# A change to a kernel

A Trainium2 kernel in raw Bass for eight cores. Each change is traced through the code before it is run; then its result is given, and at the end why.

## The inputs

From the reference program:

~~~python
kernel_name = 'mk_adj_resnorm_d1_adj_r2_a68433'
_drawn_inputs = setup_inputs
def setup_inputs(seed: int=0):
    np.random.seed(seed)
    _w = jnp.asarray
    def _rec_inputs():
        import jax
        import jax.numpy as jnp
        _gk = jax.random.key(seed)
        x = 7.22e-05 + 1 * jax.random.normal(jax.random.fold_in(_gk, 1), (3327, 512), jnp.float32)
        _w = (1.0 + jnp.arange(3327, dtype=jnp.float32)) ** (-0.5)
        _w = _w / _w.mean()
        _pij = jnp.clip(0.00480914 * _w[:, None] * _w[None, :], 0.0, 1.0)
        _a = jax.random.uniform(jax.random.fold_in(_gk, 2), (3327, 3327)) < _pij
        adj = _a.astype(jnp.int32)
        return (x, adj)
    x, adj = _rec_inputs()
    def _L0_gnn_setup():
        import jax, jax.numpy as jnp
        import numpy as np
        N, D, O = (4096, 512, 512)
        key = jax.random.key(seed)
        ks = jax.random.split(key, 6)
        s = 1.0 / np.sqrt(D)
        x = jax.random.normal(ks[0], (N, D), dtype=jnp.float32)
        adj = jax.random.randint(ks[1], (N, N), 0, 2, dtype=jnp.int32)
        Wf = jax.random.normal(ks[2], (D, D), dtype=jnp.float32) * s
        Wg = jax.random.normal(ks[3], (D, D), dtype=jnp.float32) * s
        W = jax.random.normal(ks[4], (D, O), dtype=jnp.float32) * s
        bf = jnp.zeros((D,), dtype=jnp.float32)
        bg = jnp.zeros((D,), dtype=jnp.float32)
        bW = jnp.zeros((O,), dtype=jnp.float32)
        return {'x': x, 'adj': adj, 'Wf': Wf, 'bf': bf, 'Wg': Wg, 'bg': bg, 'W': W, 'bW': bW}
    _L0_gnn_all = _L0_gnn_setup()
    _L0_gnn_in = {k: v for k, v in _L0_gnn_all.items() if k in ('Wf', 'bf', 'Wg', 'bg', 'W', 'bW')}
    del _L0_gnn_all
    return {'x': x, 'adj': adj, 'L0_gnn_Wf': _L0_gnn_in['Wf'], 'L0_gnn_bf': _L0_gnn_in['bf'], 'L0_gnn_Wg': _L0_gnn_in['Wg'], 'L0_gnn_bg': _L0_gnn_in['bg'], 'L0_gnn_W': _L0_gnn_in['W'], 'L0_gnn_bW': _L0_gnn_in['bW']}
def setup_inputs(seed=0):
    import zlib
    import numpy as np
    out = dict(_drawn_inputs(seed))
    spreads = {'L0_gnn_bf': (0.0, 0.1), 'L0_gnn_bg': (0.0, 0.46), 'L0_gnn_bW': (0.0, 0.1)}
    factors = {}
    for name, (base, spread) in spreads.items():
        noise = np.random.default_rng([zlib.crc32(name.encode()), seed]).standard_normal(out[name].shape)
        drawn = base * np.exp(spread * noise) if base else spread * noise
        out[name] = jnp.asarray(drawn.astype(out[name].dtype))
    for name, factor in factors.items():
        out[name] = (out[name] * factor).astype(out[name].dtype)
    return out
~~~

## The kernel

This version passes the check below. Parts that the changes do not touch are left out, as marked.

~~~python
from contextlib import ExitStack
import concourse.bass as bass
from concourse import mybir
ALU = mybir.AluOpType
ACT = mybir.ActivationFunctionType
AX = mybir.AxisListType
F32 = mybir.dt.float32
F16 = mybir.dt.float16
BF16 = mybir.dt.bfloat16
I32 = mybir.dt.int32
RED_MAX = bass.bass_isa.ReduceOp.max
NCORES = 8
P = 128
EPS = 1e-5
TOP = 14
PSCALE = float(2 ** TOP)
MASKED = float(2.0 ** 126)
PAD_BIAS = -1e30
LEAST_MAX = float(2.0 ** -30)
EXPONENT_BITS = 0x7F800000
HALF_BIAS = float(127 << 22)
SCALE_BITS = float((TOP + 2 * 127) << 23)
def gnn_kernel(nc, xq, xT, x_nat, adjT, x_rows, Wf, bf_cols, WgT, bg_cols, W, bW, out):
    KC, NQ = xq.shape[1:]
    T, D = x_nat.shape[1:]
    HQ = NQ // 2
    QT = HQ // 2
    ROWS = [min(P, NQ - i * P) for i in range(-(-NQ // P))]
    NR = len(ROWS)
    NPAIR = T // 2
    assert NQ == 4 * QT and NR == 4 and ROWS[-1] < P and T % 2 == 0 and KC * P == D
    SUM_GROWTH = 2.0 ** -12
    assert T * P < 2 ** 12
# ... lines 34 to 39 stand in the diff
    END_GROUPS = (4, 2, 2)
    END_TILES = sum(END_GROUPS)
    START_TILES = 12
    TAIL_TILES = 4
    Y_CUT = D // 2
    WARM_UP = 6
    HALVES = ((0, HQ), (HQ, NQ))
    FULL = (T - END_TILES) // 2
    units = [(2 * p, 2, 0, NQ) for p in range(FULL)]
# ... lines 49 to 55 left out
    soft += [(a, 2, 0, NQ) for a in range(START_TILES, T, 2)]
# ... lines 57 to 61 left out
    with ExitStack() as ctx:
        def sb(name, shape, dt):
            return ctx.enter_context(nc.sbuf_tensor(name, shape, dt))
        def sem(name):
            return ctx.enter_context(nc.semaphore(name))
# ... lines 67 to 74 stand in the diff
        att = S[:, :, :].rearrange("p t n -> p (t n)").bitcast(F16).rearrange("p (t h s n) -> p t h s n", t=T, h=2, s=2)
        adj_t = sb("adj_t", [P, ADJ_RING, 2, NQ], I32)
        sign = sb("sign", [P, SIGN_RING, 2 * NQ], BF16)
        v32 = sb("v32", [P, V_RING, 2, D], F32)
        qs = sb("qs", [P, 2, KC, NQ], F16)
        nb = sb("nb", [P, NQ], F32)
        top = sb("top", [P, 2, NQ], F32)
        total = sb("total", [P, 2, NQ], F32)
        row = sb("row", [P, NQ], F32)
        fold = sb("fold", [P, 2, HQ], F32)
        m_all = sb("m_all", [P, NQ], F32)
        ident = sb("ident", [P, P], F32)
        ones = sb("ones", [P, P], F32)
# ... lines 88 to 90 left out
        Wf_s = in_S(0, KC, D)
        WgT_s = in_S(KC * D, KC, D)
        xq_s = in_S(2 * KC * D, KC, NQ)
        f32 = in_S(2 * KC * D + KC * NQ, KC, NQ)
        fbg = in_S(2 * KC * D + 2 * KC * NQ, 1, NQ)[:, 0, :]
        xs_flat = xs[:, 0:2 * FULL, :, :].rearrange("p t s d -> p (t s d)").bitcast(F32)
        E_SIZE = 2 * NQ
        E = xs_flat[:, 0:E_RING * E_SIZE].rearrange("p (r n) -> p r n", r=E_RING)
        W_AT = E_RING * E_SIZE
        W_n = xs_flat[:, W_AT:W_AT + KC * D].rearrange("p (c d) -> p c d", c=KC)
        Ws = xs_flat[:, W_AT + KC * D:W_AT + 2 * KC * D].bitcast(F16).rearrange("p (s c d) -> p s c d", s=2, c=KC)
        Y_AT = W_AT + 2 * KC * D
        y = xs_flat[:, Y_AT:Y_AT + NR * D].rearrange("p (h d) -> p h d", h=NR)
        bWs = xs_flat[:, Y_AT + NR * D:Y_AT + (NR + 1) * D]
        u_s = qs
        Y_PARTS = [(i, 0, D, bank) for i, bank in enumerate((0, 1, 4))] + [(3, 0, Y_CUT, 5), (3, Y_CUT, D, 2)]
        bf_c = sb("bf_c", [P, KC], F32)
        bg_c = sb("bg_c", [P, KC], F32)
# ... lines 109 to 120 stand in the diff
        table_loaded = sb("table_loaded", [P, 1], F32)
        top_col = sb("top_col", [P, NQ // QT], F32)
        fin = sb("fin", [P, 6, NR], F32)
        RECIPROCAL, FACTOR, VARIANCE, RSTD, MINUS_MEAN, SHIFT = range(6)
        bn6 = sb("bn6", [P, len(Y_PARTS), 6], F32)
        bn2 = sb("bn2", [P, NR, 2], F32)
        ps = ctx.enter_context(nc.psum_tensor("ps", [P, 8, 512], F32))
        F_BANK, Q_BANK, NB_BANK = 0, 4, 0
        U_BANKS, SUM_BANK = (2, 3, 6, 7), 5
        TURN_BANK, MAX_BANK = (6, 4), (7, 5)
        f_in = [sem(f"f_in{k}") for k in range(KC)]
        wf0_in = [sem(f"wf0_in{h}") for h in range(2)]
        wg_in = [sem(f"wg_in{k}") for k in range(KC)]
        biases_in, w_in, bW_in, y_in = sem("biases_in"), sem("w_in"), sem("bW_in"), sem("y_in")
        x_in = [sem(f"x_in{n}") for n in range(NX)]
        adj_in = [sem(f"adj_in{n}") for n in range(ADJ_RING)]
        v_in = [sem(f"v_in{n}") for n in range(V_RING)]
# ... lines 138 to 147 stand in the diff
        v_scaled, v_hi, v_lo_early, v_lo = sem("v_scaled"), sem("v_hi"), sem("v_lo_early"), sem("v_lo")
        scores_done, evacuated, sign_ready, masked = (sem("scores_done"), sem("evacuated"), sem("sign_ready"),
                                                      sem("masked"))
        topped, folded, row_top, turned = sem("topped"), sem("folded"), sem("row_top"), sem("turned")
        col_ready, spread, m_ready = sem("col_ready"), sem("spread"), sem("m_ready")
        lowered, lowered_early, exp_done = sem("lowered"), sem("lowered_early"), sem("exp_done")
        att_hi, att_lo = sem("att_hi"), sem("att_lo")
        summed, row_total, sum_done, factor_ready = sem("summed"), sem("row_total"), sem("sum_done"), sem("factor_ready")
        W_hi, W_lo, u_done, u_hi, u_lo = sem("W_hi"), sem("W_lo"), sem("u_done"), sem("u_hi"), sem("u_lo")
        y_biased, y_done, y_ready = sem("y_biased"), sem("y_done"), sem("y_ready")
# ... lines 158 to 167 stand in the diff
            return len([end for end in GROUP_PAIRS if end <= pair])
        def stats_of(g):
            a, b = XGROUPS[g]
            return (X_STAT + a if g else X0_STAT), X_STAT + b
        def slot_of(u):
            a, n, lo, hi = units[u]
            bank = 2 * ((u + 1) % SLOTS)
            flat = ps[:, bank:bank + 2, :].rearrange("p b n -> p (b n)")
            return flat.rearrange("p (t n) -> p t n", t=1024 // (512 if hi - lo == NQ else 256))[:, 0:n, 0:hi - lo]
# ... lines 177 to 182 left out
        def spread_over(vec, unit):
            a, n, lo, hi = unit
            return vec[:, lo:hi].unsqueeze(1).to_broadcast([P, n, hi - lo])
# ... lines 186 to 191 left out
        def adj_slot(pair):
            return (pair - NPAIR) % ADJ_RING
# ... lines 194 to 206 left out
        def _(sp):
# ... lines 208 to 211 left out
            for k in range(KC):
                sp.dma_start(WgT_s[:, k, :], WgT[:, k, :]).then_inc(wg_in[k], 16)
# ... lines 214 to 219 left out
            for n, (a, b) in enumerate(XPIECES):
                if n == NX - 2:
                    load_adj(0)
                    load_adj(1)
                sp.dma_start(x_all[:, a:b, :], xT[:, a:b, :]).then_inc(x_in[n], 16)
# ... lines 225 to 231 left out
            for pair in range(ADJ_RING, NPAIR):
# ... lines 233 to 237 left out
            sp.dma_start(W_n, W).then_inc(w_in, 16)
            for i, n in enumerate(ROWS):
                sp.dma_start(y[0:n, i, :], x_rows[i * P:i * P + n, :]).then_inc(y_in, 16)
            sp.dma_start(bWs, bW.rearrange("(a d) -> a d", a=1).to_broadcast([P, D])).then_inc(bW_in, 16)
            for pair in range(V_RING + V_EARLY, NPAIR):
# ... lines 243 to 247 left out
        @block.gpsimd
        def _(pool):
            nc.gpsimd.memset(ident[:, :], 0.0).then_inc(ident_zeroed, 1)
            pool.wait_ge(ident_zeroed, 1)
            nc.gpsimd.affine_select(out=ident[:, :], in_=ident[:, :], compare_op=ALU.not_equal, fill=1.0, base=0,
# ... lines 253 to 287 stand in the diff
                nc.gpsimd.tensor_tensor(V[:, tiles, 1, :], v32[:, pair % V_RING, :, :], V[:, tiles, 0, :],
                                        ALU.subtract).then_inc(v_lo_early, 1)
            pool.wait_ge(m_ready, 1)
            for n in POOL_LOWERS:
                lower(nc.gpsimd, n).then_inc(lowered_early, 1)
            for n, unit in enumerate(soft):
                a, _, lo, hi = unit
                e = ring(E, n % E_RING, unit)
                pool.wait_ge(exp_done, n + 1)
                if a == 0:
                    nc.gpsimd.tensor_copy(total[:, :, lo:hi], e).then_inc(summed, 1)
                else:
                    pool.wait_ge(summed, n)
# ... lines 301 to 307 stand in the diff
                                    ALU.add).then_inc(y_biased, 1)
            short = slice(0, ROWS[-1])
            nc.gpsimd.tensor_tensor(y[short, NR - 1, :], y[short, NR - 1, :], bWs[short, :], ALU.add).then_inc(y_biased, 1)
            for i, n in enumerate(ROWS):
                pool.wait_ge(variance_ready, i + 1)
                nc.gpsimd.tensor_tensor(fin[0:n, RSTD, i:i + 1], fin[0:n, VARIANCE, i:i + 1], neg_half[0:n, :],
                                        ALU.pow).then_inc(rstd_ready, 1)
                if i < NR - 1:
                    pool.wait_ge(rstd_ready, i + 1)
                    nc.gpsimd.tensor_tensor(fin[:, SHIFT, i:i + 1], fin[:, MINUS_MEAN, i:i + 1],
                                            fin[:, RSTD, i:i + 1], ALU.mult).then_inc(shift_ready, 1)
        @block.scalar
        def _(act):
            for h in range(2):
                columns = slice(h * D // 2, (h + 1) * D // 2)
                act.dma_start(Wf_s[:, 0, columns], Wf[:, 0, columns]).then_inc(wf0_in[h], 16)
            act.dma_start(bf_c[:, :], bf_cols).then_inc(biases_in, 16)
# ... lines 325 to 328 left out
            def x_scale(pair):
                act.wait_ge(x_scaled, group_of(pair) + 1)
                tiles = slice(2 * pair, 2 * pair + 2)
                nc.scalar.activation(x_all[:, tiles, :], x_all[:, tiles, :], ACT.Copy,
                                     scale=col(sX[group_of(pair)])).then_inc(xs_scaled, 1)
            def x_high(pair):
                act.wait_ge(xs_scaled, pair + 1)
                tiles = slice(2 * pair, 2 * pair + 2)
                nc.scalar.copy(xs[:, tiles, 0, :], x_all[:, tiles, :]).then_inc(xs_hi, 1)
            def x_split(pair):
                x_scale(pair)
                x_high(pair)
            def x_bound(n):
                a, b = XPIECES[n]
                act.wait_ge(x_in[n], 16)
                first = (a - XPIECES[ACT_PIECES][0]) * D
                nc.scalar.activation(spare[:, first:first + (b - a) * D], x_all[:, a:b, :].rearrange("p t d -> p (t d)"),
                                     ACT.Square, accum_out=stats[:, X_STAT + n:X_STAT + n + 1]).then_inc(x_bounds, 1)
            def v_split(pair):
# ... lines 348 to 351 left out
                if pair < V_EARLY:
                    nc.scalar.activation(x, x, ACT.Copy, scale=col(sV)).then_inc(v_scaled, 1)
                    act.wait_ge(v_scaled, pair + 1)
                    nc.scalar.copy(hi, x).then_inc(v_hi, 1)
                else:
                    nc.scalar.activation(hi, x, ACT.Copy, scale=col(sV)).then_inc(v_hi, 1)
# ... lines 358 to 368 left out
            def copy_max(h):
                act.wait_ge(spread, h + 1)
                lo, hi = HALVES[h]
                nc.scalar.copy(m_all[:, lo:hi], ps[:, MAX_BANK[h], 0:HQ]).then_inc(m_ready, 1)
            def f_bias(m):
# ... lines 374 to 398 stand in the diff
            for n in range(ACT_PIECES, NX):
                x_bound(n)
            act.wait_ge(x_bounds, NX - ACT_PIECES)
            next_v, next_x = 0, GROUP_PAIRS[1]
            for u in range(2, NU):
                for _ in range(2 if u in X_TWICE else 1):
                    if next_x < NPAIR:
                        x_split(next_x)
# ... lines 407 to 413 left out
            def soften(n):
# ... lines 415 to 421 left out
                if a + tiles < T:
                    last = nc.scalar.activation(e, s, ACT.Exp)
                else:
                    nc.scalar.activation(e[:, 0:tiles - 1, :], s[:, 0:tiles - 1, :], ACT.Exp)
                    last = nc.scalar.activation(e[:, tiles - 1, :], s[:, tiles - 1, :], ACT.Exp, bias=pad_bias[:, :])
                last.then_inc(exp_done, 1)
                act.wait_ge(exp_done, n + 1)
                nc.scalar.activation(weights(unit, 0), halved(e, unit), ACT.Copy, scale=PSCALE).then_inc(att_hi, 1)
# ... lines 430 to 434 left out
            for n in range(SPLIT_SOFT, NS):
                soften(n)
                if n >= V_SOFT and next_v < NPAIR:
# ... lines 438 to 440 left out
            nc.scalar.activation(Ws[:, 0, :, :], W_n, ACT.Copy, scale=col(sW)).then_inc(W_hi, 1)
            for c in range(KC):
                act.wait_ge(u_done, c + 1)
                nc.scalar.activation(u_s[:, 0, c, :], ps[:, U_BANKS[c], 0:NQ], ACT.Copy,
                                     scale=SUM_GROWTH / PSCALE).then_inc(u_hi, 1)
            for i in range(NR - 1):
                act.wait_ge(shift_ready, i + 1)
                nc.scalar.activation(y[:, i, :], y[:, i, :], ACT.Identity, bias=fin[:, SHIFT, i:i + 1],
                                     scale=fin[:, RSTD, i:i + 1]).then_inc(out_ready, 1)
        @block.vector
        def _(dve):
            links = [0]
            def link(ins):
                links[0] += 1
                ins.then_inc(prep, 1)
                dve.wait_ge(prep, links[0])
            def amax(k, src):
                return nc.vector.tensor_reduce(stats[:, k:k + 1], src, AX.X if len(src.shape) == 2 else AX.XY, ALU.max,
# ... lines 459 to 472 stand in the diff
                return amax(X_STAT + n, x_all[:, a:b, :])
            def v_low(pair):
                dve.wait_ge(v_hi, pair + 1)
                tiles = slice(2 * pair, 2 * pair + 2)
                nc.vector.scalar_tensor_tensor(V[:, tiles, 1, :], v32[:, pair % V_RING, :, :], col(sV),
# ... lines 478 to 501 stand in the diff
            for k in range(KC):
                dve.wait_ge(f_in[k], 32 if k else 16)
                amax(XQ_STAT + k, xq_s[:, k, :])
                if k == 0:
                    for h in range(2):
# ... lines 507 to 554 stand in the diff
            for k in range(1, KC):
# ... lines 556 to 564 stand in the diff
                nc.vector.scalar_tensor_tensor(tiles_of(S, unit), slot_of(u), col(kX[group_of(unit[0] // 2)]),
                                               spread_over(nb, unit), ALU.mult, ALU.max).then_inc(evacuated, 1)
            def mask(u):
                unit = units[u]
                dve.wait_ge(evacuated, u + 1)
                dve.wait_ge(sign_ready, u + 1)
                nc.vector.scalar_tensor_tensor(tiles_of(S, unit), ring(sign, u % SIGN_RING, unit), MASKED, tiles_of(S, unit),
                                               ALU.mult, ALU.min).then_inc(masked, 1)
            tops = [0]
            def raise_top(u):
                a, n, lo, hi = units[u]
                dve.wait_ge(masked, u + 1)
                for b in range(a, a + n, 2):
                    if u == 0:
                        nc.vector.tensor_copy(top[:, :, lo:hi], S[:, b:b + 2, lo:hi]).then_inc(topped, 1)
                    else:
                        dve.wait_ge(topped, tops[0])
                        nc.vector.tensor_tensor(top[:, :, lo:hi], top[:, :, lo:hi], S[:, b:b + 2, lo:hi],
                                                ALU.max).then_inc(topped, 1)
                    tops[0] += 1
# ... lines 585 to 592 left out
            def max_column(h):
                dve.wait_ge(turned, h + 1)
                nc.vector.tensor_reduce(top_col[0:QT, 2 * h:2 * h + 2],
                                        ps[0:QT, TURN_BANK[h], 0:2 * P].rearrange("p (h n) -> p h n", h=2), AX.X,
# ... lines 597 to 599 left out
            def some_v():
                if next_v[0] < NPAIR:
# ... lines 602 to 605 left out
                lower(nc.vector, n).then_inc(lowered, 1)
            def weights_low(n):
                unit = soft[n]
                dve.wait_ge(att_hi, n + 1)
                nc.vector.scalar_tensor_tensor(weights(unit, 1), halved(ring(E, n % E_RING, unit), unit), PSCALE,
# ... lines 611 to 621 stand in the diff
                    dve.wait_ge(v_scale_ready, 1)
                if u > 1:
# ... lines 624 to 631 stand in the diff
            evacuate(NU - 3)
            lower_unit(0)
            lower_unit(1)
            lower_unit(2)
            weights_low(0)
            mask(NU - 3)
# ... lines 638 to 640 left out
            mask(NU - 2)
            raise_top(NU - 3)
            evacuate(NU - 1)
            weights_low(3)
            mask(NU - 1)
            raise_top(NU - 2)
# ... lines 647 to 652 left out
            for n in range(SPLIT_SOFT, NS):
                if n + 1 < NS:
                    lower_unit(n + 1)
                weights_low(n)
                if n >= V_SOFT:
# ... lines 658 to 665 stand in the diff
            link(nc.vector.reciprocal(col(out_unit), col(out_unit)))
            dve.wait_ge(W_hi, 1)
            nc.vector.scalar_tensor_tensor(Ws[:, 1, :, :], W_n, col(sW), Ws[:, 0, :, :], ALU.mult,
                                           ALU.subtract).then_inc(W_lo, 1)
            for c in range(KC):
                dve.wait_ge(u_hi, c + 1)
                nc.vector.scalar_tensor_tensor(u_s[:, 1, c, :], ps[:, U_BANKS[c], 0:NQ], SUM_GROWTH / PSCALE,
                                               u_s[:, 0, c, :], ALU.mult, ALU.subtract).then_inc(u_lo, 1)
            dve.wait_ge(sum_done, 1)
            for n, tiles in ((P, slice(0, NR - 1)), (ROWS[-1], slice(NR - 1, NR))):
                link(nc.vector.reciprocal(fin[0:n, RECIPROCAL, tiles], ps[0:n, SUM_BANK, tiles]))
                nc.vector.tensor_scalar(fin[0:n, FACTOR, tiles], fin[0:n, RECIPROCAL, tiles], sc[0:n, out_unit:out_unit + 1],
                                        None, ALU.mult).then_inc(factor_ready, 1)
            dve.wait_ge(y_biased, 2)
            dve.wait_ge(factor_ready, 2)
            def residual(part):
# ... lines 682 to 684 left out
                nc.vector.scalar_tensor_tensor(y[0:n, i, lo:hi], ps[0:n, bank, 0:hi - lo], fin[0:n, FACTOR, i:i + 1],
                                               y[0:n, i, lo:hi], ALU.mult, ALU.add).then_inc(y_ready, 1)
# ... lines 687 to 694 left out
            def variance(i):
                dve.wait_ge(mean_ready, i + 1)
                n = ROWS[i]
                if i < NR - 1:
                    nc.vector.tensor_scalar(fin[0:n, MINUS_MEAN, i:i + 1], bn2[0:n, i, 0:1], -1.0, None, ALU.mult)
                nc.vector.tensor_scalar(fin[0:n, VARIANCE, i:i + 1], bn2[0:n, i, 1:2], EPS, None,
                                        ALU.add).then_inc(variance_ready, 1)
# ... lines 702 to 717 left out
            nc.vector.tensor_scalar(y[0:n, LAST, :], y[0:n, LAST, :], bn2[0:n, LAST, 0:1], fin[0:n, RSTD, LAST:LAST + 1],
                                    ALU.subtract, ALU.mult).then_inc(last_out_ready, 1)
        @block.tensor
        def _(pe):
            pe.wait_ge(ones_ready, 1)
            for _ in range(WARM_UP):
                nc.tensor.matmul(ps[:, Q_BANK, 0:P], ones[:, :], ones[:, :], start=True, stop=True)
            for k, m in [(0, m) for m in range(KC)] + [(k, m) for m in range(KC) for k in range(1, KC)]:
                pe.wait_ge(f_in[k], 32 if k else 16)
                if k == 0:
                    pe.wait_ge(wf0_in[2 * m // KC], 16)
                last = nc.tensor.matmul(ps[:, F_BANK + m, 0:NQ], Wf_s[:, k, m * P:(m + 1) * P], xq_s[:, k, :],
# ... lines 730 to 746 stand in the diff
                dst = slot_of(u)
                if first == 0:
                    pe.wait_ge(xs_lo, (a + n) // 2)
                    if u >= SLOTS:
                        pe.wait_ge(evacuated, u - SLOTS + 1)
                for j in range(first, last_tile):
                    for k in range(KC):
                        x_hi, x_lo = (xs[:, a + j, s, k * P:(k + 1) * P] for s in range(2))
                        q_high, q_rest = (qs[:, s, k, lo:hi] for s in range(2))
                        if u == 0 and j == 0:
                            pe.wait_ge(q_hi, k + 1)
                        nc.tensor.matmul(dst[:, j, :], x_hi, q_high, start=(k == 0), stop=False)
                        nc.tensor.matmul(dst[:, j, :], x_lo, q_high, start=False, stop=False)
                        if u == 0 and j == 0:
                            pe.wait_ge(q_lo, k + 1)
                        last = nc.tensor.matmul(dst[:, j, :], x_hi, q_rest, start=False, stop=(k == KC - 1))
                if last_tile == n:
                    last.then_inc(scores_done, 1)
            def turn_max(h):
                pe.wait_ge(row_top, h + 1)
                for g in range(2):
                    start = HALVES[h][0] + g * QT
                    last = nc.tensor.transpose(ps[0:QT, TURN_BANK[h], g * P:(g + 1) * P], row[:, start:start + QT], ident[:, :])
                last.then_inc(turned, 1)
            def spread_max(h):
                pe.wait_ge(col_ready, h + 1)
                for g in range(2):
                    k = 2 * h + g
                    last = nc.tensor.transpose(ps[:, MAX_BANK[h], g * QT:(g + 1) * QT],
                                               top_col[0:QT, k:k + 1].to_broadcast([QT, P]), ident[0:QT, 0:QT])
                last.then_inc(spread, 1)
            def attend(t, lo, hi, n, chunks=range(KC)):
# ... lines 779 to 781 left out
                w_hi, w_lo = (att[:, t, h, s, :] for s in range(2))
                for c in chunks:
                    dst = ps[:, U_BANKS[c], lo:hi].rearrange("p (h n) -> p h n", n=HQ)
                    x_hi, x_lo = (V[:, t, s, c * P:(c + 1) * P] for s in range(2))
                    nc.tensor.matmul(dst, x_hi, w_hi, start=(t == 0 and lo == 0), stop=False)
                    nc.tensor.matmul(dst, x_hi, w_lo, start=False, stop=False)
                    last = nc.tensor.matmul(dst, x_lo, w_hi, start=False, stop=(t == T - 1))
                return last
# ... lines 790 to 804 stand in the diff
                elif u != LAST_UNIT[0] + 2:
                    scores(u)
            for t in range(START_TILES):
                attend(t, *HALVES[0], t // 2)
                if t == START_TILES - 6:
                    turn_max(1)
                if t == START_TILES - 5:
                    spread_max(1)
            for t in range(START_TILES):
                attend(t, *HALVES[1], SPLIT_SOFT + t // 2)
# ... lines 815 to 821 stand in the diff
            pe.wait_ge(row_total, 1)
            for i, n in enumerate(ROWS):
                last = nc.tensor.matmul(ps[0:n, SUM_BANK, i:i + 1], row[:, i * P:i * P + n], ones[:, 0:1],
                                        start=True, stop=True)
            last.then_inc(sum_done, 1)
            pe.wait_ge(W_lo, 1)
            for i, lo, hi, bank in Y_PARTS:
# ... lines 829 to 831 left out
                dst = ps[0:ROWS[i], bank, 0:hi - lo]
                for k in range(KC):
                    pe.wait_ge(u_lo, k + 1)
                    u_hi_k, u_lo_k = (u_s[:, s, k, rows] for s in range(2))
                    nc.tensor.matmul(dst, u_hi_k, Ws[:, 0, k, lo:hi], start=(k == 0), stop=False)
                    nc.tensor.matmul(dst, u_hi_k, Ws[:, 1, k, lo:hi], start=False, stop=False)
                    last = nc.tensor.matmul(dst, u_lo_k, Ws[:, 0, k, lo:hi], start=False, stop=(k == KC - 1))
                last.then_inc(y_done, 1)
def build_program(nc, shapes, out_shape):
    args = [nc.dram_tensor(name, shape, I32 if name == "adjT" else F32, kind="ExternalInput").ap()
# ... lines 842 to 880 left out
~~~

## The check

Each version is built for the chip and then run in the instruction-level simulator with its race detector on. The run must end, and the outputs must be finite and agree with the reference within bounds. A version can fail by a data race, a semaphore race, a deadlock, NaN or inf, wrong values, a read of memory that it has not written, or a refusal by the build. The simulator fills memory that was never written with NaN and refuses most reads of bytes that still belong to an earlier tile.

## Change 1, to the kernel above

~~~diff
--- before.py
+++ after.py
@@ -34,6 +34,10 @@
     XPIECES = [(0, 4), (4, 8), (8, 12), (12, 16), (16, 20), (20, 24), (24, T)]
     XGROUPS = [(0, 1), (1, 2), (2, 4), (4, len(XPIECES))]
     NG = len(XGROUPS)
+    JOIN_WIDTH = (4,) + (1,) * (NG + 1)
+    JOIN_BANKS = ((0, 1), (2, 3), (0, 1), (0, 1), (6, 7), (0, 1))
+    NJ = len(JOIN_WIDTH)
+    W_JOIN = NJ - 1
     GROUP_PAIRS = [XPIECES[b - 1][1] // 2 for _, b in XGROUPS]
     ACT_PIECES = 5
     ADJ_RING, SIGN_RING, V_RING, E_RING, SLOTS = 4, 3, 3, 3, 3
@@ -67,8 +71,6 @@
         xs = sb("xs", [P, T, 2, D], F16)
         V = sb("V", [P, T, 2, D], F16)
         xs_late = xs[:, T - 8:T, :, :].rearrange("p t s d -> p (t s d)")
-        Wg_s = xs_late[:, 0:2 * KC * D].rearrange("p (s c d) -> p s c d", s=2, c=KC)
-        f_s = xs_late[:, 2 * KC * D:2 * KC * (D + NQ)].rearrange("p (s c n) -> p s c n", s=2, c=KC)
         spare = xs_late.bitcast(F32)
         x_all = V[:, :, :, :].rearrange("p t s d -> p t (s d)").bitcast(F32)
         S = sb("S", [P, T, NQ], F32)
@@ -109,12 +111,11 @@
         neg_bg = sb("neg_bg", [P, KC], F32)
         NX = len(XPIECES)
         X0_STAT, X_STAT = 0, 1
-        XQ_STAT, WF_STAT, BF_STAT = (X_STAT + NX + i * KC for i in range(3))
-        WG_STAT = BF_STAT + 1
-        W_STAT = WG_STAT + KC
-        NSTAT = W_STAT + 1
+        XQ_STAT, WF_STAT, WG_STAT = (X_STAT + NX + i * KC for i in range(3))
+        NSTAT = WG_STAT + KC
         stats = sb("stats", [P, NSTAT], F32)
-        stats_all = sb("stats_all", [P, NSTAT], F32)
+        peak = sb("peak", [P, NJ, 4], F32)
+        peak_row = sb("peak_row", [4, NJ], F32)
         sc = sb("sc", [P, 32], F32)
         pad_bias = sb("pad_bias", [P, 1], F32)
         neg_half = sb("neg_half", [P, 1], F32)
@@ -138,10 +139,10 @@
         ident_zeroed, ident_ready, ones_ready, half_ready = (sem("ident_zeroed"), sem("ident_ready"),
                                                              sem("ones_ready"), sem("half_ready"))
         nbg_ready, fbg_ready, f_done, f_ready = sem("nbg_ready"), sem("fbg_ready"), sem("f_done"), sem("f_ready")
-        f_bound, f_scaled, f_hi, f_lo = sem("f_bound"), sem("f_scaled"), sem("f_hi"), sem("f_lo")
-        wg_scaled, wg_hi, wg_lo = sem("wg_scaled"), sem("wg_hi"), sem("wg_lo")
         q_done, q_hi, q_lo, nb_done, nb_ready = sem("q_done"), sem("q_hi"), sem("q_lo"), sem("nb_done"), sem("nb_ready")
-        stats_ready, stats_joined, x_bounds, prep = sem("stats_ready"), sem("stats_joined"), sem("x_bounds"), sem("prep")
+        peak_ready, peak_turned, peak_joined, peak_spread = (sem("peak_ready"), sem("peak_turned"), sem("peak_joined"),
+                                                             sem("peak_spread"))
+        x_bounds, prep = sem("x_bounds"), sem("prep")
         x_scaled, q_scaled, w_scaled = sem("x_scaled"), sem("q_scaled"), sem("w_scaled")
         v_scale_ready = sem("v_scale_ready")
         xs_scaled, xs_hi, xs_lo = sem("xs_scaled"), sem("xs_hi"), sem("xs_lo")
@@ -158,10 +159,10 @@
         bn_done, mean_ready, variance_ready = sem("bn_done"), sem("mean_ready"), sem("variance_ready")
         rstd_ready, shift_ready = sem("rstd_ready"), sem("shift_ready")
         out_ready, last_out_ready, stored = sem("out_ready"), sem("last_out_ready"), sem("stored")
-        mXq, mWf, mWg, mF, mQ, mW = range(6)
-        sWg, sF, sQ, sW, sV = range(6, 11)
-        mX, sX, kX = (range(11 + i * NG, 11 + (i + 1) * NG) for i in range(3))
-        kQ, out_unit, exponent = (11 + 3 * NG + i for i in range(3))
+        mXq, mWf, mWg, mBf, mF, mQ, mW = range(7)
+        sQ, sW, sV = range(7, 10)
+        mX, sX, kX = (range(10 + i * NG, 10 + (i + 1) * NG) for i in range(3))
+        out_unit, exponent = (10 + 3 * NG + i for i in range(2))
         def col(k):
             return sc[:, k:k + 1]
         def group_of(pair):
@@ -253,35 +254,13 @@
                                     pattern=[[-1, P]], channel_multiplier=1).then_inc(ident_ready, 1)
             nc.gpsimd.memset(neg_half[:, :], -0.5).then_inc(half_ready, 1)
             pool.wait_ge(half_ready, 1)
-            def join(n, a, b):
-                pool.wait_ge(stats_ready, n + 1)
-                nc.gpsimd.partition_all_reduce(stats_all[:, a:b], stats[:, a:b], P, RED_MAX).then_inc(stats_joined, 1)
             def x_low(pair):
                 pool.wait_ge(xs_hi, pair + 1)
                 tiles = slice(2 * pair, 2 * pair + 2)
                 nc.gpsimd.tensor_tensor(xs[:, tiles, 1, :], x_all[:, tiles, :], xs[:, tiles, 0, :],
                                         ALU.subtract).then_inc(xs_lo, 1)
-            join(0, XQ_STAT, BF_STAT + 1)
-            join(1, WG_STAT, WG_STAT + KC)
-            def wg_low(k):
-                pool.wait_ge(wg_hi, k + 1)
-                nc.gpsimd.tensor_tensor(Wg_s[:, 1, k, :], WgT_s[:, k, :], Wg_s[:, 0, k, :], ALU.subtract).then_inc(wg_lo, 1)
-            for k in range(KC - 1):
-                wg_low(k)
-            join(2, *stats_of(0))
-            wg_low(KC - 1)
-            x_low(0)
-            join(3, *stats_of(1))
-            for pair in range(1, GROUP_PAIRS[1]):
+            for pair in range(NPAIR):
                 x_low(pair)
-            for g in range(2, NG):
-                if g < NG - 1:
-                    join(g + 2, *stats_of(g))
-                for pair in range(GROUP_PAIRS[g - 1], GROUP_PAIRS[g]):
-                    x_low(pair)
-                    if pair == GROUP_PAIRS[NG - 2] - 2:
-                        pool.wait_ge(x_bounds, NX - ACT_PIECES)
-                        join(NG + 1, *stats_of(NG - 1))
             for pair in range(V_EARLY):
                 pool.wait_ge(v_hi, pair + 1)
                 tiles = slice(2 * pair, 2 * pair + 2)
@@ -301,7 +280,6 @@
                     nc.gpsimd.tensor_tensor(total[:, :, lo:hi], total[:, :, lo:hi], e, ALU.add).then_inc(summed, 1)
             pool.wait_ge(summed, NS)
             nc.gpsimd.tensor_tensor(row[:, :], total[:, 0, :], total[:, 1, :], ALU.add).then_inc(row_total, 1)
-            join(NG + 2, W_STAT, W_STAT + 1)
             pool.wait_ge(y_in, 16 * NR)
             pool.wait_ge(bW_in, 16)
             nc.gpsimd.tensor_tensor(y[:, 0:NR - 1, :], y[:, 0:NR - 1, :], bWs.unsqueeze(1).to_broadcast([P, NR - 1, D]),
@@ -374,25 +352,17 @@
                 act.wait_ge(f_done, m + 1)
                 nc.scalar.activation(f32[:, m, :], ps[:, F_BANK + m, 0:NQ], ACT.Identity,
                                      bias=bf_c[:, m:m + 1]).then_inc(f_ready, 1)
-            f_bias(0)
-            f_bias(1)
             for m in range(KC):
-                if m >= 2:
-                    f_bias(m)
-                act.wait_ge(wg_scaled, m + 1)
-                nc.scalar.copy(Wg_s[:, 0, m, :], WgT_s[:, m, :]).then_inc(wg_hi, 1)
-                act.wait_ge(f_ready, m + 1)
-                nc.scalar.activation(f_s[:, 0, m, :], f32[:, m, :], ACT.Copy, scale=col(sF)).then_inc(f_hi, 1)
+                f_bias(m)
             x_high(0)
-            x_scale(1)
+            x_split(1)
+            for pair in range(GROUP_PAIRS[0], GROUP_PAIRS[1]):
+                x_split(pair)
             act.wait_ge(q_scaled, 1)
             for m in range(KC):
                 act.wait_ge(q_done, m + 1)
-                nc.scalar.activation(qs[:, 0, m, :], ps[:, Q_BANK + m, 0:NQ], ACT.Copy, scale=col(kQ)).then_inc(q_hi, 1)
-            x_high(1)
+                nc.scalar.activation(qs[:, 0, m, :], ps[:, Q_BANK + m, 0:NQ], ACT.Copy, scale=col(sQ)).then_inc(q_hi, 1)
             edge_sign(0)
-            for pair in range(GROUP_PAIRS[0], GROUP_PAIRS[1]):
-                x_split(pair)
             act.wait_ge(nb_done, 1)
             nc.scalar.copy(nb[:, :], ps[:, NB_BANK, 0:NQ]).then_inc(nb_ready, 1)
             edge_sign(1)
@@ -459,14 +429,19 @@
                                                apply_absolute_value=True)
             def scale_of(dst, maximum, n=1):
                 bounds = sc[:, maximum:maximum + n]
-                link(nc.vector.tensor_scalar(bounds, bounds, LEAST_MAX, None, ALU.max))
                 exponents = sc[:, exponent:exponent + n].bitcast(I32)
                 link(nc.vector.tensor_scalar(exponents, bounds.bitcast(I32), EXPONENT_BITS, None, ALU.bitwise_and))
                 return nc.vector.tensor_scalar(sc[:, dst:dst + n].bitcast(I32), exponents, -1.0, SCALE_BITS, ALU.mult,
                                                ALU.add)
-            def joined(n, dst, a, b):
-                dve.wait_ge(stats_joined, n + 1)
-                link(nc.vector.tensor_reduce(col(dst), stats_all[:, a:b], AX.X, ALU.max))
+            def peak_over_partitions(n):
+                dve.wait_ge(peak_turned, n + 1)
+                w = JOIN_WIDTH[n]
+                nc.vector.tensor_reduce(peak_row[0:w, n:n + 1], ps[0:w, JOIN_BANKS[n][0], 0:P], AX.X,
+                                        ALU.max).then_inc(peak_joined, 1)
+            def take_peak(n, dst):
+                dve.wait_ge(peak_spread, n + 1)
+                w = JOIN_WIDTH[n]
+                link(nc.vector.tensor_scalar(sc[:, dst:dst + w], ps[:, JOIN_BANKS[n][1], 0:w], LEAST_MAX, None, ALU.max))
             def x_max(n):
                 a, b = XPIECES[n]
                 dve.wait_ge(x_in[n], 16)
@@ -478,24 +453,23 @@
                                                V[:, tiles, 0, :], ALU.mult, ALU.subtract).then_inc(v_lo, 1)
             def q_low(m):
                 dve.wait_ge(q_hi, m + 1)
-                nc.vector.scalar_tensor_tensor(qs[:, 1, m, :], ps[:, Q_BANK + m, 0:NQ], col(kQ), qs[:, 0, m, :],
+                nc.vector.scalar_tensor_tensor(qs[:, 1, m, :], ps[:, Q_BANK + m, 0:NQ], col(sQ), qs[:, 0, m, :],
                                                ALU.mult, ALU.subtract).then_inc(q_lo, 1)
             def unscale(dst, s, t):
                 link(nc.vector.tensor_tensor(col(dst), col(s), col(t), ALU.mult))
                 link(nc.vector.reciprocal(col(dst), col(dst)))
-            def x_group(g):
+            def x_peak(g):
                 if XGROUPS[g][1] == NX:
-                    dve.wait_ge(stats_joined, g + 3)
-                    sums = stats_all[:, X_STAT + ACT_PIECES:X_STAT + NX].bitcast(I32)
+                    dve.wait_ge(x_bounds, NX - ACT_PIECES)
+                    sums = stats[:, X_STAT + ACT_PIECES:X_STAT + NX].bitcast(I32)
                     link(nc.vector.tensor_scalar(sums, sums, 1, None, ALU.logical_shift_right))
                     link(nc.vector.tensor_scalar(sums, sums, HALF_BIAS, None, ALU.add))
-                joined(g + 2, mX[g], *stats_of(g))
+                a, b = stats_of(g)
+                nc.vector.tensor_reduce(peak[:, g + 1, 0:1], stats[:, a:b], AX.X, ALU.max).then_inc(peak_ready, 1)
+            def x_group(g):
+                take_peak(g + 1, mX[g])
                 scale_of(sX[g], mX[g]).then_inc(x_scaled, 1)
                 dve.wait_ge(x_scaled, g + 1)
-            def f_low(m):
-                dve.wait_ge(f_hi, m + 1)
-                nc.vector.scalar_tensor_tensor(f_s[:, 1, m, :], f32[:, m, :], col(sF), f_s[:, 0, m, :], ALU.mult,
-                                               ALU.subtract).then_inc(f_lo, 1)
             nc.vector.memset(ones[:, :], 1.0).then_inc(ones_ready, 1)
             dve.wait_ge(ident_ready, 1)
             nc.vector.tensor_scalar(pad_bias[:, :], ident[:, P - 1:P], PAD_BIAS, None, ALU.mult)
@@ -507,48 +481,35 @@
                         dve.wait_ge(wf0_in[h], 16)
                 amax(WF_STAT + k, Wf_s[:, k, :])
             dve.wait_ge(biases_in, 32)
-            amax(BF_STAT, bf_c[:, :]).then_inc(stats_ready, 1)
             nc.vector.tensor_scalar(neg_bg[:, :], bg_c[:, :], -1.0, None, ALU.mult).then_inc(nbg_ready, 1)
             for k in range(KC):
                 dve.wait_ge(wg_in[k], 16)
-                last = amax(WG_STAT + k, WgT_s[:, k, :])
-                if k == KC - 1:
-                    last.then_inc(stats_ready, 1)
-                if k == 1:
-                    dve.wait_ge(stats_joined, 1)
-                    nc.vector.tensor_reduce(sc[:, mXq:mXq + 2], stats_all[:, XQ_STAT:BF_STAT].rearrange(
-                        "p (g c) -> p g c", c=KC), AX.X, ALU.max).then_inc(f_bound, 1)
-                elif k == 2:
-                    dve.wait_ge(f_bound, 1)
-                    nc.vector.tensor_scalar(col(mF), col(mXq), col(mWf), float(D), ALU.mult, ALU.mult).then_inc(f_bound, 1)
-                elif k == 3:
-                    dve.wait_ge(f_bound, 2)
-                    nc.vector.tensor_tensor(col(mF), col(mF), stats_all[:, BF_STAT:BF_STAT + 1], ALU.add).then_inc(f_bound, 1)
-            dve.wait_ge(f_bound, 3)
-            joined(1, mWg, WG_STAT, WG_STAT + KC)
-            link(nc.vector.tensor_scalar(col(mQ), col(mF), col(mWg), float(D), ALU.mult, ALU.mult))
-            scale_of(sWg, mWg, 3).then_inc(f_scaled, 1)
-            dve.wait_ge(f_scaled, 1)
-            for k in range(KC):
-                nc.vector.tensor_scalar(WgT_s[:, k, :], WgT_s[:, k, :], col(sWg), None, ALU.mult).then_inc(wg_scaled, 1)
-            unscale(kQ, sWg, sF)
-            nc.vector.tensor_tensor(col(kQ), col(kQ), col(sQ), ALU.mult).then_inc(q_scaled, 1)
-            f_low(0)
+                amax(WG_STAT + k, WgT_s[:, k, :])
+            link(nc.vector.tensor_reduce(peak[:, 0, 3:4], bf_c[:, :], AX.X, ALU.max, apply_absolute_value=True))
+            nc.vector.tensor_reduce(peak[:, 0, 0:3], stats[:, XQ_STAT:NSTAT].rearrange("p (g c) -> p g c", c=KC), AX.X,
+                                    ALU.max).then_inc(peak_ready, 1)
             assert XGROUPS[0][1] == 1 and XGROUPS[1] == (1, 2)
             first, end = XPIECES[0]
             dve.wait_ge(x_in[0], 16)
             amax(X_STAT, x_all[:, first:end // 2, :])
-            f_low(1)
-            amax(X0_STAT, x_all[:, end // 2:end, :]).then_inc(stats_ready, 1)
-            f_low(2)
+            link(amax(X0_STAT, x_all[:, end // 2:end, :]))
+            x_peak(0)
+            peak_over_partitions(0)
+            take_peak(0, mXq)
+            link(nc.vector.tensor_scalar(col(mF), col(mXq), col(mWf), float(D), ALU.mult, ALU.mult))
+            link(nc.vector.tensor_tensor(col(mF), col(mF), col(mBf), ALU.add))
+            link(nc.vector.tensor_scalar(col(mQ), col(mF), col(mWg), float(D), ALU.mult, ALU.mult))
+            scale_of(sQ, mQ).then_inc(q_scaled, 1)
+            dve.wait_ge(q_scaled, 1)
+            peak_over_partitions(1)
             x_group(0)
             nc.vector.tensor_scalar(x_all[:, 0:2, :], x_all[:, 0:2, :], col(sX[0]), None, ALU.mult).then_inc(xs_scaled, 1)
-            f_low(3)
-            x_max(1).then_inc(stats_ready, 1)
-            dve.wait_ge(q_scaled, 1)
-            for m in range(KC):
-                q_low(m)
+            unscale(kX[0], sQ, sX[0])
+            link(x_max(1))
+            x_peak(1)
+            peak_over_partitions(2)
             x_group(1)
+            unscale(kX[1], sQ, sX[1])
             dve.wait_ge(f_ready, KC)
             dve.wait_ge(nbg_ready, 1)
             nc.vector.tensor_scalar(fbg, f32[:, 0, :], neg_bg[:, 0:1], None, ALU.mult).then_inc(fbg_ready, 1)
@@ -556,9 +517,14 @@
                 dve.wait_ge(fbg_ready, k)
                 nc.vector.scalar_tensor_tensor(fbg, f32[:, k, :], neg_bg[:, k:k + 1], fbg, ALU.mult,
                                                ALU.add).then_inc(fbg_ready, 1)
-            unscale(kX[0], sQ, sX[0])
-            unscale(kX[1], sQ, sX[1])
             x_max(2)
+            for m in range(KC):
+                q_low(m)
+            link(x_max(3))
+            x_peak(2)
+            peak_over_partitions(3)
+            x_group(2)
+            unscale(kX[2], sQ, sX[2])
             def evacuate(u):
                 unit = units[u]
                 dve.wait_ge(scores_done, u + 1)
@@ -611,11 +577,11 @@
                                                weights(unit, 0), ALU.mult, ALU.subtract).then_inc(att_lo, 1)
             for u in range(LAST_UNIT[0] + 1):
                 evacuate(u)
-                if u < ACT_PIECES - 3:
-                    last = x_max(u + 3)
-                    if u + 4 == XGROUPS[2][1] or u + 4 == ACT_PIECES:
-                        last.then_inc(stats_ready, 1)
-                if u == ACT_PIECES - 2:
+                if u == 1:
+                    link(x_max(4))
+                    x_peak(3)
+                if u == 3:
+                    peak_over_partitions(4)
                     x_group(3)
                     unscale(kX[3], sQ, sX[3])
                     nc.vector.tensor_reduce(col(sV), sc[:, sX[0]:sX[0] + NG], AX.X, ALU.min).then_inc(v_scale_ready, 1)
@@ -624,8 +590,6 @@
                     raise_top(u - 1)
                 mask(u)
                 if u == 0:
-                    x_group(2)
-                    unscale(kX[2], sQ, sX[2])
                     raise_top(u)
             fold_max(0)
             max_column(0)
@@ -658,8 +622,10 @@
                     some_v()
                 if n == NS - 3:
                     dve.wait_ge(w_in, 16)
-                    amax(W_STAT, W_n).then_inc(stats_ready, 1)
-            joined(NG + 2, mW, W_STAT, W_STAT + 1)
+                    nc.vector.tensor_reduce(peak[:, W_JOIN, 0:1], W_n, AX.XY, ALU.max,
+                                            apply_absolute_value=True).then_inc(peak_ready, 1)
+            peak_over_partitions(W_JOIN)
+            take_peak(W_JOIN, mW)
             scale_of(sW, mW).then_inc(w_scaled, 1)
             dve.wait_ge(w_scaled, 1)
             link(nc.vector.tensor_scalar(col(out_unit), col(sV), col(sW), SUM_GROWTH, ALU.mult, ALU.mult))
@@ -730,17 +696,41 @@
                                         start=(k == 0), stop=(k == KC - 1))
                 if k == KC - 1:
                     last.then_inc(f_done, 1)
+            def turn_peak(n):
+                pe.wait_ge(peak_ready, n + 1)
+                w = JOIN_WIDTH[n]
+                nc.tensor.transpose(ps[0:w, JOIN_BANKS[n][0], 0:P], peak[:, n, 0:w], ident[:, :]).then_inc(peak_turned, 1)
+            def spread_peak(n):
+                pe.wait_ge(peak_joined, n + 1)
+                w = JOIN_WIDTH[n]
+                nc.tensor.transpose(ps[:, JOIN_BANKS[n][1], 0:w], peak_row[0:w, n:n + 1].to_broadcast([w, P]),
+                                    ident[0:w, 0:w]).then_inc(peak_spread, 1)
+            def q_part(k, m):
+                last = nc.tensor.matmul(ps[:, Q_BANK + m, 0:NQ], WgT_s[:, k, m * P:(m + 1) * P], f32[:, k, :],
+                                        start=(k == 0), stop=(k == KC - 1))
+                if k == KC - 1:
+                    last.then_inc(q_done, 1)
+            pe.wait_ge(ident_ready, 1)
             for k in range(KC):
-                pe.wait_ge(wg_lo, k + 1)
-                pe.wait_ge(f_lo, k + 1)
+                pe.wait_ge(wg_in[k], 16)
+                pe.wait_ge(f_ready, k + 1)
+                if k == 2:
+                    pe.wait_ge(f_ready, KC)
                 for m in range(KC):
-                    w_hi, w_lo = (Wg_s[:, h, k, m * P:(m + 1) * P] for h in range(2))
-                    dst = ps[:, Q_BANK + m, 0:NQ]
-                    nc.tensor.matmul(dst, w_hi, f_s[:, 0, k, :], start=(k == 0), stop=False)
-                    nc.tensor.matmul(dst, w_hi, f_s[:, 1, k, :], start=False, stop=False)
-                    last = nc.tensor.matmul(dst, w_lo, f_s[:, 0, k, :], start=False, stop=(k == KC - 1))
-                    if k == KC - 1:
-                        last.then_inc(q_done, 1)
+                    q_part(k, m)
+                    if (k, m) == (0, 1):
+                        pe.wait_ge(f_ready, 2)
+                        turn_peak(0)
+                    if (k, m) == (0, 3):
+                        spread_peak(0)
+                    if (k, m) == (2, 0):
+                        turn_peak(1)
+                    if (k, m) == (2, 1):
+                        spread_peak(1)
+                    if (k, m) == (3, 2):
+                        turn_peak(2)
+                    if (k, m) == (3, 3):
+                        spread_peak(2)
             def scores(u, first=0, last_tile=None):
                 a, n, lo, hi = units[u]
                 last_tile = n if last_tile is None else last_tile
@@ -790,15 +780,26 @@
             for u in range(NU):
                 if u == SLOTS - 1:
                     pe.wait_ge(nb_ready, 1)
+                    pe.wait_ge(x_scaled, 3)
                 if u == LAST_UNIT[0] + 1:
-                    pe.wait_ge(ident_ready, 1)
                     scores(u)
                     turn_max(0)
                     scores(u + 1, 0, 1)
                     spread_max(0)
                     scores(u + 1, 1)
+                elif u == 0:
+                    scores(u)
+                    turn_peak(3)
+                elif u == 2:
+                    scores(u)
+                    turn_peak(4)
+                elif u == 3:
+                    scores(u, 0, 1)
+                    spread_peak(4)
+                    scores(u, 1)
                 elif u == 1:
                     scores(u, 0, 1)
+                    spread_peak(3)
                     pe.wait_ge(fbg_ready, KC)
                     nc.tensor.matmul(ps[:, NB_BANK, 0:NQ], ones[:, :], fbg, start=True, stop=True).then_inc(nb_done, 1)
                     scores(u, 1)
@@ -815,7 +816,10 @@
             FIRST_FULL = 2 * SPLIT_SOFT - START_TILES // 2
             for t in range(START_TILES, T - TAIL_TILES):
                 attend(t, 0, NQ, FIRST_FULL + t // 2)
+            turn_peak(W_JOIN)
             for c in range(KC):
+                if c == 1:
+                    spread_peak(W_JOIN)
                 for t in range(T - TAIL_TILES, T):
                     last = attend(t, 0, NQ, FIRST_FULL + t // 2, [c])
                 last.then_inc(u_done, 1)
~~~

### Trace

1. Hunks in order.
 - Constants: JOIN_WIDTH=(4,1,1,1,1,1) since NG=4; JOIN_BANKS; NJ=6; W_JOIN=5.
 - Wg_s and f_s leave xs_late.
 - BF_STAT, W_STAT and stats_all go; peak [P,6,4] and peak_row [4,6] arrive.
 - f_bound, f_scaled, f_hi, f_lo, wg_* and stats_* semaphores go; peak_ready, peak_turned, peak_joined and peak_spread arrive.
 - sc columns are renumbered; sWg, sF and kQ go, mBf arrives.
 - Pool loses every join and wg_low; x_low becomes one loop over NPAIR.
 - ACT does f_bias 0..3, x_high(0), x_split(1), x_split(2..3), then q_hi with sQ.
 - DVE gets peak_over_partitions, take_peak and x_peak, a new prologue, and new work at u==1 and u==3.
 - The W maximum goes through peak[:,5].
 - PE computes Q in fp32 from WgT_s and f32, with turn_peak and spread_peak interleaved there, in the scores loop and in the tail.

2. Sizes. `assert NQ == 4 * QT` with 3327 nodes over 8 cores fits NQ=416; T=26, NPAIR=13, END_TILES=8, FULL=(26-8)//2=9. So units 0..8 are (2p, 2, 0, NQ). Stats columns: XQ=8, WF=12, WG=16, NSTAT=20. `stats[:, XQ_STAT:NSTAT]` is 12 columns, three groups of 4, giving mXq, mWf, mWg in peak 0..2, and bf in peak 3. take_peak(0) writes four columns from mXq: mXq, mWf, mWg, mBf, in the declared order. sc use ends at exponent=23, below 32.

3. Are the transposes legal and shaped right? turn_peak(0) puts [128,4] into ps[0:4, 0, 0:128]; the reduce gives peak_row[0:4, 0:1]; spread_peak(0) transposes a [4,128] broadcast with ident[0:4,0:4] into [128,4]. Entry (p,j) is peak_row[j]. All fp32 into PSUM, TensorE's only output, and DVE reads only one PSUM tensor per instruction. The form is that of spread_max. `pe.wait_ge(ident_ready, 1)` now precedes the Q loop, which covers the wait removed at LAST_UNIT[0]+1.

4. Does join 0 hit F banks still being read? Its banks are 0 and 1; `pe.wait_ge(f_ready, 2)` stands before turn_peak(0), and f_bias(0) and (1) have then read them. Join 1 uses banks 2 and 3 at (2,0), after `if k == 2: pe.wait_ge(f_ready, KC)`. Q accumulates in banks 4..7, and the Trainium skill's PSUM page confines first_mm clearing to one bank, so no group loses its bits.

5. Reuse of banks 0 and 1 by joins 2 and 3: turn_peak(2) follows PE's own wait for peak_joined 1, so bank 0 has been read. spread_peak(2) waits for peak_joined 3, which DVE raises after the link in take_peak(0). Join 3 repeats this one step later, and NB_BANK 0 is written only after spread_peak(3) has waited for peak_joined 4. scores(2) in banks 0 and 1 follows nb_ready and `x_scaled, 3`. These accesses are ordered.

6. Prologue waits, by hand. DVE raises peak_ready to 1 (join 0) and to 2 (x_peak(0)), then waits peak_turned 1. PE reaches turn_peak(0) after F and needs only f_ready 2 from ACT. spread_peak(0) comes after peak_joined 1. DVE goes on: q_scaled, peak_over_partitions(1), x_group(0), x_peak(1) raising peak_ready to 3, peak_over_partitions(2), x_group(1). PE serves these at (2,0), (2,1), (3,2), (3,3). ACT's x_split(2..3) needs x_scaled 2, which does not need q_hi. No cycle here.

7. Units 0 and 1. PE runs scores(0) with q_lo from DVE, then turn_peak(3) waiting for peak_ready 4. DVE raises it in x_peak(2), before the evacuation loop. peak_over_partitions(3) is also before the loop, raising peak_joined to 4, and PE's spread_peak(3) inside unit 1 then goes. x_group(2) on DVE gets peak_spread 4 although nothing has been evacuated: unit 1 uses banks 4 and 5, free since q_lo 4. So DVE enters its loop.

8. Loop on DVE, `evacuate(u)` being first in each trip and beginning with `dve.wait_ge(scores_done, u + 1)`. u=0: scores_done 1. u=1: scores_done 2, x_max(4), then x_peak(3) once x_bounds is 2; peak_ready becomes 5. PE at u=2: after nb_ready and x_scaled 3 it runs scores(2), scores_done 3, then turn_peak(4), satisfied by peak_ready 5. Bank 6 was Q's; q_lo 4 was awaited in scores(0).

9. Who raises peak_joined to 5, needed by spread_peak(4)? PE at u=3 runs `scores(u, 0, 1)`, then `spread_peak(4)`, then `scores(u, 1)`. The first call has last_tile=1 and n=2, so `if last_tile == n` is false and scores_done remains 3. spread_peak(4) runs `pe.wait_ge(peak_joined, 5)`. Joins 0..3 have given 4. The fifth increment is in peak_over_partitions(4), which DVE issues under `if u == 3:`, after `evacuate(u)` of that same trip.

10. evacuate(3) waits for scores_done 4. Only `scores(3, 1)` on PE can give that, and it stands behind spread_peak(4). So DVE waits for PE's second half of unit 3 while PE waits for DVE's work that follows evacuate(3).

11. Could another branch take u=3, or another increment meet either wait? The first branch needs LAST_UNIT[0]+1 == 3. LAST_UNIT's definition is left out, but DVE's tail evacuates from NU-3 on after the loop through LAST_UNIT[0], so LAST_UNIT[0]=NU-4; with at least nine full units plus end units this exceeds 3. The other source of peak_joined is W_JOIN, later on DVE. scores_done has no other source for unit 3. Both queues wait in program order, so no schedule escapes it.

12. Remaining places, briefly. kX=1/(sQ*sX) agrees with q now scaled directly by sQ. sums are halved before the partition maximum instead of after; the step is monotone. WgT_s and f32 in S are read by PE before scores_done 1, so evacuate(0) cannot overwrite live weights. x_high(0) waits for DVE's xs_scaled before ACT adds its own, so those counts are not mixed. W_JOIN's turn and spread wait for peak_ready 6 and peak_joined 6; they are never reached.

13. Weighing: banks, shapes and the other waits close. The circular wait at unit 3 is certain: PE needs peak_joined 5 between the two tiles of unit 3, and DVE gives it only after both tiles. The forecast is that the kernel stops there, found by the build or by the simulator.

Verdict before the run: it deadlocks (chance of passing: 3 in 100).

### Result

The version deadlocked.

~~~text
DeadlockException: Deadlock detected!
simulate(): machine quiescent with 53 timeline(s) still parked — deadlock:
  core 0 I-1201: parked on SemWait { wait: SyncWait { sync_type: semaphore, id: 143, ant_name: Some("peak_joined"), wait_mode: sem_ge_imm, wait_value: Some(5), wait_reg: None }, receive_overhead_ns: 29 }
  core 0 I-157: parked on SemWait { wait: SyncWait { sync_type: semaphore, id: 152, ant_name: Some("xs_hi"), wait_mode: sem_ge_imm, wait_value: Some(9), wait_reg: None }, receive_overhead_ns: 35 }
~~~

## Trying a fix

Steps 9 and 10 of the trace found this fault. The parked `peak_joined` wait for 5 is `spread_peak(4)`, between the tiles of unit 3, and its increment stands behind `evacuate(3)`. Pool's `xs_hi` wait for 9 follows: pair 8 needs the fourth `x_scaled`, from `x_group(3)`.

~~~diff
--- before.py
+++ after.py
@@ -581,6 +581,7 @@
                     link(x_max(4))
                     x_peak(3)
+                if u == 2:
+                    peak_over_partitions(4)
                 if u == 3:
-                    peak_over_partitions(4)
                     x_group(3)
                     unscale(kX[3], sQ, sX[3])
~~~

In trip 2 the vector engine needs only `scores_done` 3 and `peak_turned` 5, both raised before unit 3 starts, so `peak_joined` reaches 5 without unit 3. `x_group(3)` stays in trip 3 and finds the spread issued. Banks 6 and 7 belong to no score slot. The main risk is a later fault that the stop hid, in the maximum of W or in left-out waits; it looks modest. Chance of passing: 85 in 100.

The patched version passed the check.

The run confirms that the cycle is gone and that no second fault shows; the patched version was not run on a chip. The patch cures the fault. Trip 2's `raise_top(1)` and `mask(2)` now wait behind `turn_peak(4)`. `spread_peak(4)` after `scores(3, 1)` was another place (not run). "needs only" holds for reaching the increment, not for the whole trip: `mask` also does `dve.wait_ge(sign_ready, u + 1)`.

## Why change 1 failed

The rule comes from the code: each engine's queue waits in order, so two waits that each stand in front of the other's increment are never met. Before the change, `x_group(3)` also ran at u = 3 (`ACT_PIECES - 2`), but Pool's `partition_all_reduce` joined the maxima and PE was not in the chain. The Trainium skill's hang-debugging page names an unsatisfiable set of waits as a cause of hangs, so a chip would hang too (not run).

The trace in hindsight. The forecast was right. Steps 9 and 10 decided it: "The first call has last_tile=1 and n=2".

Step 1 has one loose item: "wg_*" among the semaphores that go. `wg_scaled`, `wg_hi` and `wg_lo` go; `wg_in` stays, as in `pe.wait_ge(wg_in[k], 16)`. Nothing later rests on it.

Step 11 inferred LAST_UNIT[0]=NU-4 from the printed `evacuate(NU - 3)` after the loop, since the definition is left out. The parked wait agrees with the ordinary u == 3 branch being taken. The patched version passed, which agrees with steps 3 to 8 on banks, shapes and the prologue.

To carry over. When a cross-engine reduction moves into a queue that also produces work, as here between the two tiles of a unit on PE, check that the partner's answering instruction does not stand behind a wait for a count that this queue raises only after its own wait for the answer, such as that unit's completion count.
